# A change to a kernel

A Trainium2 kernel in raw Bass. Each change is traced through the code before it is run; then its result is given, and at the end why.

## The inputs

From the reference program:

~~~python
kernel_name = 'mk_sandwich_d1_jaxref_r4_667b44'
~~~

The reference program's inputs, by name, type and shape:

~~~text
L0_attn_x: float32 [2, 2048, 256]
L0_attn_Wq: float32 [1024, 256]
L0_attn_Wk: float32 [1024, 256]
L0_attn_Wv: float32 [1024, 256]
L0_attn_Wa: float32 [1024, 256]
L0_attn_ba: float32 [1024]
L0_attn_Wb: float32 [16, 256]
L0_attn_bb: float32 [16]
L0_attn_Wg: float32 [16, 256]
L0_attn_bg: float32 [16]
L0_attn_WaR: float32 [1024, 256]
L0_attn_baR: float32 [1024]
L0_attn_Wo: float32 [256, 1024]
L0_attn_ln_w: float32 [256]
L0_attn_ln_b: float32 [256]
L0_ffn_router_w: float32 [64, 256]
L0_ffn_e_bias: float32 [64]
L0_ffn_Wg: float32 [64, 256, 128]
L0_ffn_Wu: float32 [64, 256, 128]
L0_ffn_Wd: float32 [64, 128, 256]
L0_ffn_SWg: float32 [256, 256]
L0_ffn_SWu: float32 [256, 256]
L0_ffn_SWd: float32 [256, 256]
~~~

## The kernel

This version passes the check below. Parts that the changes do not touch are left out, as marked.

~~~python
import collections
from contextlib import ExitStack
import concourse.bass as bass
from concourse import mybir
ALU = mybir.AluOpType
ACT = mybir.ActivationFunctionType
F32 = mybir.dt.float32
AX_X = mybir.AxisListType.X
P = 128
C = 64
NB = 6
NW = 2
Q = 32
EPS = 1e-5
K_TINY = 1e-24
STREAMS = [(0, 0), (0, 1), (1, 0), (1, 1)]
# ... lines 17 to 28 left out
SMALL = {"V": "act", "KT": "act", "A": "dve", "PQ": "dve", "RQ": "dve", "Z": "act", "X": "act",
         "KS": "dve", "KR": "act", "U": "act", "PR": "dve", "W": "act", "O": "out", "SU": "dve", "RU": "dve",
# ... lines 31 to 33 left out
def order_of_jobs(n, chunks):
# ... lines 35 to 37 left out
    ends = [("A", f"{g}{h}") for g, h in STREAMS] * front
    if n < 0:
        return ends + two("V")
    jobs = [("XT", "")] * front + two("KS") + two("a") * front + two("KR") + two("r") * front + [("BG", "")] * front
    jobs += [("RT", "")] + [("PQ", str(i)) for i in range(4)] + two("k") * front + [("RL", "")] + two("RQ")
    jobs += [("KT", f"{g}{h}") for g in range(2) for h in range(2)] + two("q") * front + [("SG", "")]
    jobs += two("Z") + two("X") + two("U") + two("PR") + two("SU") + two("NS") * front + two("O") + [("SD", "")]
    jobs += two("W") + two("RU") + ends + [("RK", "")] * route + [("OUT", "")] + two("V") * front
    return jobs
class Order:
    def __init__(self, chunks):
        self.chunks = chunks
        self.engine, self.emptied, self.done, self.before = {}, {}, {}, {}
        for table, banks in ((SMALL, NB), (WIDE, NW)):
# ... lines 52 to 54 left out
            for p, (n, kind, name) in enumerate(mine):
                seen[table[kind]] += 1
                signalled += kind != "O"
                self.engine[n, name] = ("" if table is SMALL else "front_", table[kind])
                self.done[n, name] = (p, signalled)
                self.before[n, name] = (mine[p - banks][0], mine[p - banks][2]) if p >= banks else None
                self.emptied[n, name] = seen[table[kind]]
    def bank(self, t, n, name):
        p = self.done[n, name][0]
        return t.ps[p % NB] if self.engine[n, name][0] == "" else t.ps[NB + p % NW]
# ... lines 65 to 76 left out
def wait_done(eng, t, o, n, name):
    eng.wait_ge(t.sem["front_mm" if o.engine[n, name][0] else "mm_done"], o.done[n, name][1])
def wait_emptied(eng, t, o, n, name):
    front, engine = o.engine[n, name]
    if engine == "out":
        eng.wait_ge(t.sem["out_emptied"], o.emptied[n, name])
    else:
        eng.wait_ge(t.sem["front_" + engine if front else engine + "_emptied"], o.emptied[n, name])
# ... lines 85 to 89 left out
def alloc_shared(nc, ctx):
# ... lines 91 to 94 left out
    t.ps = [ctx.enter_context(nc.psum_tensor(f"bank{i}", [P, 512], F32)) for i in range(8)]
    names = ["consts_loaded", "x_loaded", "x_res_loaded",
             "mm_done", "front_mm", "dve_emptied", "act_emptied", "out_emptied", "front_dve", "front_act",
# ... lines 98 to 100 left out
             "N_ready", "T_ready", "inv_s_ready", "inv_r_ready", "B_ready", "BR_ready", "O_begun", "O_done",
# ... lines 102 to 110 left out
    t.sem, t.sems = semaphores(nc, ctx, names)
# ... lines 112 to 139 left out
def alloc_attention(nc, ctx, t):
# ... lines 141 to 144 left out
    t.wo = sb("wo", [P, 8, 256])
    t.wbg = sb("wbg", [P, 2, 2, 16])
    t.gate_bias = sb("gate_bias", [P, 2, 8])
    t.bg_bias = sb("bg_bias", [P, 2, 16])
# ... lines 149 to 154 left out
    t.ones_pair = sb("ones_pair", [P, P])
    t.blank = sb("blank", [P, ROW])
    t.S, t.R = sb("S", [P, 16, C]), sb("R", [P, 16, C])
# ... lines 158 to 166 left out
    t.kplus_both = sb("kplus", [P, 2, 1024])
    t.kplus = [t.kplus_both[:, g, :].rearrange("p (u n) -> p u n", n=C) for g in range(2)]
    t.kminus = [t.c[:, 0, :, :], t.c[:, 1, :, :]]
    t.pq = sb("pq", [P, 2, 16, C])
    t.rqplus = sb("rqplus", [P, 16, C])
    t.V, t.KRt = sb("V", [P, 16, C]), sb("KRt", [P, 16, C])
    t.bgz = sb("bgz", [P, 2, 16])
    t.beta = [sb(f"beta{i}", [P, 2, 16]) for i in range(2)]
    t.L = [sb("L_s", [P, 16, C]), sb("L_r", [P, 16, C])]
    t.T, t.N, t.Z = (sb(n, [P, 32, Q]) for n in ("T", "N", "Z"))
    t.D = t.T
    t.tri, t.step = sb("tri", [P, Q, Q]), sb("step", [P, 256])
    t.inv = [sb("inv_s", [P, 16, C]), sb("inv_r", [P, 16, C])]
    t.pqT = sb("pqT", [P, 16, 2, C])
    t.rqT = sb("rqT", [P, 16, C])
    t.kT = [sb("kT_s", [P, 16, C]), sb("kT_r", [P, 16, C])]
    t.B, t.U = sb("B", [P, 16, C]), sb("U", [P, 16, C])
    t.BR = sb("BR", [P, 16, C])
# ... lines 185 to 199 left out
    t.sum0, t.sum1, t.row = ring("sum0_"), ring("sum1_"), ring("row")
    t.eps = ctx.enter_context(nc.sbuf_tensor("eps", [P, 1], F32))
    t.fin_stats = ctx.enter_context(nc.sbuf_tensor("fin_stats", [P, 4, 6], F32))
    t.fin_mv = ctx.enter_context(nc.sbuf_tensor("fin_mv", [P, 2, 4, 2], F32))
    t.fin_tmp = ctx.enter_context(nc.sbuf_tensor("fin_tmp", [P, 2, 2, 4], F32))
def bc(ap, n):
    p, u = ap.shape
    return ap.rearrange("p (u o) -> p u o", o=1).broadcast_to([p, u, n])
def over(ap, u):
    p, n = ap.shape
# ... lines 210 to 215 stand in the diff
    link(nc.vector.tensor_tensor(t.sfc[:], t.score[:], t.e_bias[:], ALU.add))
    for g in range(G):
        last = nc.vector.max(t.top[:, g, :], t.sfc[:, 8 * g:8 * g + 8])
    link(last)
    link(nc.vector.tensor_tensor(t.gsum[:], t.top[:, :, 0], t.top[:, :, 1], ALU.add))
def route_groups(nc, t, link):
    link(nc.vector.max(t.gtop[:], t.gsum[:]))
    link(nc.vector.memset(t.gtop[:, 4:8], BIG))
    link(nc.vector.match_replace(out=t.grep[:], in_to_replace=t.gtop[:], in_values=t.gsum[:], imm_value=-BIG))
    link(nc.vector.tensor_scalar(t.gmask[:], t.grep[:], -BIG, None, ALU.is_equal))
    link(nc.vector.tensor_tensor(t.sfc[:].rearrange("p (g e) -> p g e", e=8),
                                 t.sfc[:].rearrange("p (g e) -> p g e", e=8), bc(t.gmask[:], 8), ALU.mult))
# ... lines 228 to 238 left out
    before, after = t.pages[(n + 1) % 2], t.pages[n % 2]
# ... lines 240 to 259 left out
        ins = nc.vector.scalar_tensor_tensor(out=t.page_seen[:, i, :], in0=t.pages[n % 2][:], scalar=t.tile_of[:, i:i + 1],
                                             in1=t.page_seen[:, i, :], op0=ALU.is_le, op1=ALU.add)
# ... lines 262 to 267 left out
def scatter_row(nc, t, table, row, k):
    nc.gpsimd.indirect_dma_start(
        out=table, out_offset=bass.IndirectOffsetOnAxis(ap=t.place8_i[:, k:k + 1], axis=0),
# ... lines 271 to 281 left out
def shared_up(nc, t, ps):
    for w, at in ((t.shg, 0), (t.shu, 256)):
        for half in range(2):
            for kt in range(2):
                mm = nc.tensor.matmul(ps[:, at + P * half:at + P * half + P], w[:, kt, P * half:P * half + P],
                                      t.xfs[:, kt, :], start=(kt == 0), stop=(kt == 1))
    return mm
def shared_down(nc, t, ps):
    for half in range(2):
        mm = nc.tensor.matmul(ps[:, 0:256], t.sh_h[:, P * half:P * half + P], t.shd[:, half, :],
                              start=(half == 0), stop=(half == 1))
# ... lines 293 to 298 left out
def invert_steps(nc, t, link, begin, end):
    s = t.tri
    for k in range(begin, end):
        rest = Q - 1 - k
# ... lines 303 to 308 left out
        else:
            step = t.step[:, 0:k * rest].rearrange("p (c i) -> p c i", i=rest)
            link(nc.vector.tensor_tensor(step, s[:, 0:k, k:k + 1].broadcast_to([P, k, rest]), over(s[:, k, k + 1:Q], k), ALU.mult))
            link(nc.vector.tensor_tensor(s[:, 0:k, k + 1:Q], s[:, 0:k, k + 1:Q], step, ALU.add))
def norm_matmul(nc, t, ps, i):
    squares = t.tri[:].rearrange("p c i -> p (c i)")
    for m in range(2):
        mm = nc.tensor.matmul(ps[:, 256 * m:256 * m + 256], t.ones_pair[:, :],
                              squares[:, 512 * i + 256 * m:512 * i + 256 * m + 256], start=True, stop=True)
    return mm
def key_norms(nc, t, link, sums):
    link(nc.scalar.activation(sums, sums, ACT.Ln, bias=t.tiny[:, 1:2]))
    nc.scalar.activation(sums, sums, ACT.Exp, scale=-0.5).then_inc(t.sem["norm_ready"], 1)
# ... lines 322 to 328 stand in the diff
            mm = nc.tensor.matmul(dst, t.ones_pair[C * j:C * j + 1, C * j:C * j + C],
                                  t.bg_bias[C * j:C * j + 1, :, :].rearrange("p g u -> p (g u)")[:, b:32:2],
                                  start=False, stop=True)
    return mm
def gate_exp(nc, t, ps):
    return nc.scalar.activation(t.bgz[:].rearrange("p g u -> p (g u)"), ps[:, 0:32], ACT.Exp, scale=-1.0)
def row_coefficients(nc, t, beta):
    for g, h in STREAMS:
        half = slice(8 * h, 8 * h + 8)
        nc.gpsimd.tensor_tensor(t.L[g][:, half, :], bc(beta[:, g, half], C), over(t.neg_strict[:], 8),
                                ALU.mult).then_inc(t.sem["coef_ready"], 1)
def attention(nc, t, chunks, X, d):
    o = Order(chunks)
    with nc.Block() as block:
        half = [slice(8 * h, 8 * h + 8) for h in range(2)]
# ... lines 344 to 346 left out
        def _(sp):
            def blank_pages(n, begin, end):
                for i in range(begin, end):
                    sp.dma_start(d.table[P * i + 1:P * i + P + 1, :], t.blank[:, :]).then_inc(
                        t.sem[f"blank{n % 3}_stored"], 16)
            for n in range(chunks):
                front, route, ahead = flags(n)
                first = blank_before(n)
                sp.dma_start(d.acc1[P * n:P * n + P, :], t.blank[:, 0:256]).then_inc(t.sem["zero_stored"], 16)
                blank_pages(n, first, (3 * first + blank_before(n + 1)) // 4)
# ... lines 357 to 365 left out
                blank_pages(n, (3 * first + blank_before(n + 1)) // 4, (first + blank_before(n + 1)) // 2)
                sp.wait_ge(t.sem["N_ready"], n + 1)
                blank_pages(n, (first + blank_before(n + 1)) // 2, blank_before(n + 1))
# ... lines 369 to 373 left out
            for n in range(chunks - 3, chunks):
                wait_blank(sp, t, n)
            sp.wait_ge(t.sem["zero_stored"], 16 * (chunks + 1))
            sp.wait_ge(t.sem["x_res_loaded"], 32 * chunks)
            sp.wait_ge(t.sem["x2_stored"], 32 * chunks)
            sp.wait_ge(t.sem["sh_stored"], 32 * chunks)
        @block.tensor
        def _(pe):
            def begin(n, name):
# ... lines 383 to 397 stand in the diff
                        for j in range(2):
                            r = slice(C * j, C * j + C)
                            mm = nc.tensor.matmul(ps[r, C * i:C * i + C], lhsT(r, u), rhs(r, u),
                                                  start=(m == 0), stop=(m == len(pairs) - 1))
                return mm
            def units(n, name, h, pairs):
                products(begin(n, name), h, pairs).then_inc(t.sem["mm_done"], 1)
            def of(x):
                return lambda r, u: x[r, u, :]
            def projection(n, name, w, i):
                ps = begin(n, name)
                for m in range(4):
                    for kt in range(2):
                        hp = 4 * i + m
                        mm = nc.tensor.matmul(ps[:, P * m:P * m + P], w[:, kt, P * hp:P * hp + P],
                                              t.xnT[:, kt, :], start=(kt == 0), stop=(kt == 1))
# ... lines 414 to 428 stand in the diff
                                                      start=(kt == 0), stop=(kt == 1))
                    mm.then_inc(t.sem["mm_done"], 1)
            triangles(-1)
            values(-1)
            for n in range(chunks):
                front, route, ahead = flags(n)
                if front:
                    ps = begin(n, "XT")
                    need(pe, t, "xhat_ready", o.base("xhat_ready", n))
                    for kt in range(2):
# ... lines 439 to 453 stand in the diff
                    ps = begin(n, "BG")
                    gate_matmuls(nc, t, ps).then_inc(t.sem["front_mm"], 1)
                ps = begin(n, "RT")
                pe.wait_ge(t.sem["xf_ready"], n + 1)
                for kt in range(2):
                    mm = nc.tensor.transpose(ps[:, P * kt:P * kt + P], t.xrow[n % 2][:, P * kt:P * kt + P], t.ident[:, :])
                mm.then_inc(t.sem["front_mm"], 1)
                need(pe, t, "queries_made", o.base("queries_made", n))
                for i in range(4):
                    ps = begin(n, f"PQ{i}")
                    for m in range(4):
                        u = 4 * i + m
                        for j in range(2):
                            r = slice(C * j, C * j + C)
                            mm = nc.tensor.matmul(ps[r, 2 * C * m:2 * C * m + 2 * C], t.kminus[0][r, u, :],
                                                  t.pq[r, :, u, :], start=True, stop=True)
                    mm.then_inc(t.sem["mm_done"], 1)
# ... lines 471 to 473 left out
                ps = begin(n, "RL")
# ... lines 475 to 478 left out
                for h in range(2):
                    units(n, f"RQ{h}", h, [(of(t.kminus[1]), of(t.rqplus))])
                for g in range(2):
                    for h in range(2):
                        units(n, f"KT{g}{h}", h, [(of(t.kminus[g]), lambda r, u: t.eye[r, :])])
# ... lines 484 to 486 left out
                ps = begin(n, "SG")
                shared_up(nc, t, ps).then_inc(t.sem["front_mm"], 1)
                pe.wait_ge(t.sem["N_ready"], n + 1)
                for g in range(2):
                    ps = begin(n, f"Z{g}")
                    for u in range(16):
                        for j in range(2):
                            top, low = slice(C * j, C * j + Q), slice(C * j + Q, C * j + C)
                            mm = nc.tensor.matmul(ps[top, Q * u:Q * u + Q], t.L[g][low, u, 0:Q], t.N[low, 16 * g + u, :],
                                                  start=True, stop=True)
                    mm.then_inc(t.sem["mm_done"], 1)
                pe.wait_ge(t.sem["T_ready"], n + 1)
                for g in range(2):
                    wait_emptied(pe, t, o, n, f"Z{g}")
                    ps = begin(n, f"X{g}")
                    for u in range(16):
                        for j in range(2):
                            top = slice(C * j, C * j + Q)
                            mm = nc.tensor.matmul(ps[top, Q * u:Q * u + Q], t.T[top, 16 * g + u, :],
                                                  t.Z[top, 16 * g + u, :], start=True, stop=True)
                    mm.then_inc(t.sem["mm_done"], 1)
# ... lines 508 to 519 stand in the diff
                    pe.wait_ge(t.sem["keys_squared"], n + 1)
# ... lines 521 to 542 stand in the diff
                    triangles(n)
                if route:
                    ps = begin(n, "RK")
                    pe.wait_ge(t.sem["sel_ready"], o.base("sel_ready", n + 1))
                    rank_matmuls(nc, t, ps).then_inc(t.sem["front_mm"], 1)
                ps = begin(n, "OUT")
                for h in range(2):
                    wait_emptied(pe, t, o, n, f"O{h}")
                for hp in range(8):
                    both = t.V[:, 2 * hp:2 * hp + 2, :].rearrange("p b n -> p (b n)")
                    mm = nc.tensor.matmul(ps[:, 0:256], both, t.wo[:, hp, :], start=(hp == 0), stop=(hp == 7))
                mm.then_inc(t.sem["mm_done"], 1)
# ... lines 555 to 557 left out
        def _(dve):
# ... lines 559 to 563 left out
            def mm(n, name):
                wait_done(dve, t, o, n, name)
                return o.bank(t, n, name)
            def ln_stats(i, src):
                link(nc.vector.bn_stats(t.stats[:, i, :], src))
                nc.vector.bn_aggr(t.mv[:, i, :], t.stats[:, i, :]).then_inc(t.sem["ln_var_ready"], 1)
            def ln_apply(i, order, dst, src):
                dve.wait_ge(t.sem["ln_guess_ready"], order)
                dve.wait_ge(t.sem["ln_var_ready"], order)
                return nc.vector.tensor_scalar(dst, src, t.mv[:, i, 0:1], t.ln_tmp[:, i, 1:2],
                                               ALU.subtract, ALU.mult)
            def masked(n):
# ... lines 576 to 582 stand in the diff
                nc.vector.tensor_tensor_scan(t.c[:, gate, :, :].rearrange("p u n -> p (u n)"), t.restart[:],
                                             t.z[:, gate, :], 0.0, ALU.mult, ALU.add).then_inc(t.sem["scan_done"], 1)
            masked(-1)
            for n in range(chunks):
                front, route, ahead = flags(n)
                norms = o.base("ln_var_ready", n)
                dve.wait_ge(t.sem["act_diag"], 2 * n + 2)
                dve.wait_ge(t.sem["pool_diag"], 2 * n + 2)
                link(nc.vector.transpose(t.tri[:], t.D[:].rearrange("p n c -> p c n")))
                ln_stats(2, t.y[:, :])
# ... lines 593 to 596 left out
                nc.vector.tensor_tensor(t.y[:], t.x_res[:], t.y[:], ALU.add).then_inc(t.sem["x2_made"], 1)
                dve.wait_ge(t.sem["x2_made"], n + 1)
                ln_stats(3, t.y[:, :])
                if ahead:
                    dve.wait_ge(t.sem["x_loaded"], 32 * n + 32)
                    ln_stats(0, t.x_new[:, :])
                invert_steps(nc, t, link, 7, 11)
                if n >= 2:
                    wait_done(dve, t, o, n - 2, "RT")
                ln_apply(3, norms + 2, t.xrow[n % 2][:, 0:256], t.y[:, :]).then_inc(t.sem["xf_ready"], 1)
# ... lines 607 to 613 stand in the diff
                if ahead:
                    res = t.res[(n + 2) % 3]
                    ln_apply(0, norms + 3, res[:, :], t.x_new[:, :]).then_inc(t.sem["res_ready"], 1)
                    dve.wait_ge(t.sem["res_ready"], n + 1)
                    ln_stats(1, res[:, :])
                invert_steps(nc, t, link, 11, 15)
                for i in range(4):
                    ps = mm(n, f"PQ{i}")
                    nc.vector.tensor_tensor(t.pqT[:, 4 * i:4 * i + 4, :, :].rearrange("p u g n -> p u (g n)"),
# ... lines 623 to 625 left out
                if front:
                    wait_emptied(dve, t, o, n, "BG")
                    beta = t.beta[(n + 1) % 2]
                    link(nc.vector.tensor_scalar(beta[:], t.bgz[:], 1.0, None, ALU.add))
                    nc.vector.reciprocal(beta[:], beta[:]).then_inc(t.sem["beta_ready"], 1)
# ... lines 631 to 634 left out
                for h in range(2):
                    ps = mm(n, f"RQ{h}")
                    nc.vector.tensor_tensor(t.rqT[:, half[h], :], blk(ps[:, :]), over(t.pq_mask[:, 1, :], 8),
# ... lines 638 to 641 left out
                nc.vector.transpose(t.T[:].rearrange("p n c -> p c n"), t.tri[:]).then_inc(t.sem["T_ready"], 1)
                if front:
                    wait_done(dve, t, o, n, "KT11")
                    running_sum(n, 0)
                    running_sum(n, 1)
                dve.wait_ge(t.sem["sh_sig_ready"], n + 1)
                shared_hidden_on_vector(nc, t, link, mm(n, "SG")).then_inc(t.sem["front_dve"], 1)
                if route:
                    wait_emptied(dve, t, o, n, "RL")
                    route_scores(nc, t, link)
# ... lines 652 to 666 stand in the diff
                if front:
                    keys = t.k[:].rearrange("p u n -> p (u n)")
                    dve.wait_ge(t.sem["norm_ready"], n + 1)
                    link(nc.vector.tensor_tensor(keys, keys, t.tri[:].rearrange("p c i -> p (c i)"), ALU.mult))
                    dve.wait_ge(t.sem["dec_ready"], 2 * n + 2)
                    c2 = t.c[:].rearrange("p g u n -> p g (u n)")
                    nc.vector.tensor_tensor(c2, over(keys, 2), c2, ALU.mult)
                    nc.vector.tensor_tensor(t.kplus_both[:], over(keys, 2), t.z[:], ALU.mult).then_inc(t.sem["plus_made"], 1)
                    nc.vector.tensor_tensor(t.pq[:, 0, :, 1:C], t.k[:, :, 1:C], t.dec[:, 0, :, 0:C - 1], ALU.mult)
                    nc.vector.tensor_copy(t.pq[:, 0, :, 0:1], t.k[:, :, 0:1])
                dve.wait_ge(t.sem["O_begun"], n + 1)
                for h in range(2):
                    ps = mm(n, f"SU{h}")
                    nc.vector.tensor_tensor(t.S[:, half[h], :], blk(ps[:, :]), t.S[:, half[h], :],
                                            ALU.add).then_inc(t.sem["dve_emptied"], 1)
                wait_emptied(dve, t, o, n, "SU1")
                nc.vector.tensor_tensor(t.S[:], t.S[:], bc(t.dec_end[n % 2][:, 0, :], C),
                                        ALU.mult).then_inc(t.sem["states_ready"], 1)
                if front:
                    wait_emptied(dve, t, o, n, "q1")
                    nc.vector.tensor_tensor(t.pq[:, 1, :, :], t.q[:], t.dec[:, 0, :, :], ALU.mult)
                    nc.vector.tensor_tensor(t.rqplus[:], t.q[:], t.dec[:, 1, :, :], ALU.mult)
                    nc.vector.tensor_copy(t.dec_end[(n + 1) % 2][:], t.dec[:, :, :, C - 1]).then_inc(t.sem["queries_made"], 1)
                for h in range(2):
                    ps = mm(n, f"RU{h}")
                    nc.vector.tensor_tensor(t.R[:, half[h], :], blk(ps[:, :]), t.R[:, half[h], :],
                                            ALU.add).then_inc(t.sem["dve_emptied"], 1)
                wait_emptied(dve, t, o, n, "RU1")
                nc.vector.tensor_tensor(t.R[:], t.R[:], bc(t.dec_end[n % 2][:, 1, :], C),
# ... lines 696 to 711 left out
        def _(act):
# ... lines 713 to 717 left out
            def mm(n, name):
                wait_done(act, t, o, n, name)
                return o.bank(t, n, name)
            def empty(n, name, dst):
                ps = mm(n, name)
                nc.scalar.copy(dst, blk(ps[:, :])).then_inc(t.sem["act_emptied"], 1)
            def front_copy(n, name, dst):
                ps = mm(n, name)
                nc.scalar.copy(dst, blk(ps[:, :])).then_inc(t.sem["front_act"], 1)
# ... lines 727 to 731 left out
            def diagonal(n, g):
                wait_emptied(act, t, o, n, f"A{g}1")
                for q in (0, 2):
                    r = slice(Q * q, Q * q + Q)
                    ins = nc.scalar.copy(t.D[r, 16 * g:16 * g + 16, :], t.L[g][r, :, 0:Q])
# ... lines 737 to 752 left out
            def empty_values(n):
                for h in range(2):
                    empty(n, f"V{h}", t.V[:, half[h], :])
# ... lines 756 to 758 left out
            for n in range(chunks):
# ... lines 760 to 763 left out
                if front:
                    ps = mm(n, "XT")
                    for kt in range(2):
                        ins = nc.scalar.activation(t.xnT[:, kt, :], ps[:, P * kt:P * kt + P], ACT.Identity,
                                                   bias=t.lnb[:, kt:kt + 1], scale=t.lnw[:, kt:kt + 1])
                    ins.then_inc(t.sem["front_act"], 1)
                ln_guess(3, norms + 2)
                if ahead:
                    ln_guess(0, norms + 3)
# ... lines 773 to 779 stand in the diff
                    gate_exp(nc, t, mm(n, "BG")).then_inc(t.sem["front_act"], 1)
                    log_gate(n, 0)
                ps = mm(n, "RT")
                nc.scalar.copy(t.xfs[:], ps[:, 0:2 * P].rearrange("p (k n) -> p k n", n=P)).then_inc(t.sem["front_act"], 1)
                if ahead:
                    ln_guess(1, norms + 4)
                if front:
                    front_copy(n, "k0", t.k[:, half[0], :])
                    front_copy(n, "k1", t.k[:, half[1], :])
# ... lines 789 to 791 left out
                for g in range(2):
                    for h in range(2):
                        empty(n, f"KT{g}{h}", t.kT[g][:, half[h], :])
                if front:
                    front_copy(n, "q0", t.q[:, half[0], :])
                    front_copy(n, "q1", t.q[:, half[1], :])
# ... lines 798 to 801 left out
                def inverse_diagonal(q):
                    r = slice(Q * q, Q * q + Q)
                    return nc.scalar.copy(t.inv[0][r, :, Q * (q % 2):Q * (q % 2) + Q], t.N[r, 0:16, :])
                inverse_diagonal(0)
                inverse_diagonal(1)
                for g in range(2):
                    ps = mm(n, f"Z{g}")
                    for j in range(2):
                        r = slice(C * j, C * j + Q)
                        ins = nc.scalar.copy(t.Z[r, 16 * g:16 * g + 16, :], ps[r, :].rearrange("p (u n) -> p u n", n=Q))
# ... lines 812 to 814 left out
                for g in range(2):
                    ps = mm(n, f"X{g}")
                    for j in range(2):
                        r = slice(C * j, C * j + Q)
                        ins = nc.scalar.copy(t.inv[g][r, :, Q:2 * Q], ps[r, :].rearrange("p (u n) -> p u n", n=Q))
                    ins.then_inc(t.sem["act_emptied"], 1)
                if front:
                    tri = t.tri[:].rearrange("p c i -> p (c i)")
                    act.wait_ge(t.sem["T_ready"], n + 1)
                    wait_emptied(act, t, o, n, "k1")
# ... lines 825 to 831 stand in the diff
                    for i in range(2):
                        ps = mm(n, f"NS{i}")
                        nc.scalar.activation(tri[:, 512 * i:512 * i + 512], ps[:, :], ACT.Relu,
                                             bias=t.tiny[:, 0:1]).then_inc(t.sem["front_act"], 1)
                    wait_emptied(act, t, o, n, "NS1")
                    key_norms(nc, t, link, tri)
                ps = mm(n, "SD")
                need(act, t, "sh_stored", 32 * n)
                nc.scalar.copy(t.sh_y[:], ps[:, 0:256]).then_inc(t.sem["front_act"], 1)
# ... lines 841 to 850 stand in the diff
                    empty_values(n)
        @block.gpsimd
        def _(pool):
            def diagonal(n):
                for g in range(2):
                    wait_emptied(pool, t, o, n, f"A{g}1")
                    for q in (1, 3):
                        r = slice(Q * q, Q * q + Q)
                        ins = nc.gpsimd.tensor_copy(t.D[r, 16 * g:16 * g + 16, :], t.L[g][r, :, Q:2 * Q])
# ... lines 860 to 862 left out
            for n in range(chunks):
# ... lines 864 to 878 left out
                for q in range(4):
                    r = slice(Q * q, Q * q + Q)
                    ins = nc.gpsimd.tensor_copy(t.inv[1][r, :, Q * (q % 2):Q * (q % 2) + Q], t.N[r, 16:32, :])
                ins.then_inc(t.sem["inv_r_ready"], 1)
                pool.wait_ge(t.sem["inv_r_ready"], n + 1)
                if front:
                    wait_done(pool, t, o, n, "Z1")
                    pool.wait_ge(t.sem["beta_ready"], n + 1)
                    row_coefficients(nc, t, t.beta[(n + 1) % 2])
                if n >= 2:
                    pool.wait_ge(t.sem["BR_ready"], 2 * n + 1)
                    scatter_row(nc, t, d.table, t.xrow[(n - 1) % 2], 5)
                    pool.wait_ge(t.sem["BR_ready"], 2 * n + 2)
                    scatter_row(nc, t, d.table, t.xrow[(n - 1) % 2], 6)
                    pool.wait_ge(t.sem["O_begun"], n + 1)
# ... lines 894 to 897 left out
def first_front(nc, t, X, d, consts, late):
    with nc.Block() as block:
        half = [slice(8 * h, 8 * h + 8) for h in range(2)]
        @block.sync
        def _(sp):
# ... lines 903 to 906 left out
            for dst, src in consts:
                sp.dma_start(dst, src).then_inc(t.sem["consts_loaded"], 16)
            for dst, src in late:
                sp.dma_start(dst, src).then_inc(t.sem["late_loaded"], 16)
# ... lines 911 to 914 left out
        def _(pool):
# ... lines 916 to 922 left out
            nc.gpsimd.memset(t.S[:], 0.0)
# ... lines 924 to 931 left out
            nc.gpsimd.memset(t.R[:], 0.0)
            nc.gpsimd.memset(t.y[:], 0.0)
            nc.gpsimd.memset(t.x_res[:], 0.0)
            nc.gpsimd.memset(t.inv[0][:], 0.0)
            nc.gpsimd.memset(t.inv[1][:], 0.0)
# ... lines 937 to 941 left out
            row_coefficients(nc, t, t.beta[0])
            pool.wait_ge(t.sem["key_ready"], 1)
            for g in range(2):
                pool.wait_ge(t.sem["dec_ready"], g + 1)
                nc.gpsimd.tensor_tensor(t.kminus[g][:], t.k[:], t.c[:, g, :, :], ALU.mult)
                nc.gpsimd.tensor_tensor(t.kplus[g][:], t.k[:], t.dec[:, g, :, :], ALU.mult)
            nc.gpsimd.tensor_copy(t.pq[:, 0, :, 0:1], t.k[:, :, 0:1])
            nc.gpsimd.tensor_tensor(t.pq[:, 0, :, 1:C], t.k[:, :, 1:C], t.dec[:, 0, :, 0:C - 1], ALU.mult)
            pool.wait_ge(t.sem["front_act"], 3)
            nc.gpsimd.tensor_tensor(t.pq[:, 1, :, :], t.q[:], t.dec[:, 0, :, :], ALU.mult)
            nc.gpsimd.tensor_tensor(t.rqplus[:], t.q[:], t.dec[:, 1, :, :], ALU.mult)
        @block.vector
        def _(dve):
# ... lines 955 to 961 left out
            for i, (src, dst) in enumerate(((t.x_new, t.res[0]), (t.res[0], t.xhat), (t.xrow[1], t.res[1]), (t.res[1], t.xhat))):
# ... lines 963 to 968 left out
                ins = nc.vector.tensor_scalar(dst[:, :], src[:, 0:256], t.mv[:, i, 0:1], t.ln_tmp[:, i, 1:2],
# ... lines 970 to 976 left out
            for gate in range(2):
                for i in range(2):
                    dve.wait_ge(t.sem["front_mm"], 1 + 2 * gate + i + 1)
                    nc.vector.tensor_tensor(
                        t.z[:, gate, 512 * i:512 * i + 512].rearrange("p (m n) -> p m n", n=P),
                        t.ps[2 * gate + i][:, :].rearrange("p (m n) -> p m n", n=P),
                        bc(t.gate_bias[:, gate, 4 * i:4 * i + 4], P), ALU.add).then_inc(t.sem["front_dve"], 1)
# ... lines 984 to 990 left out
            link(nc.vector.tensor_scalar(t.beta[0][:], t.bgz[:], 1.0, None, ALU.add))
            nc.vector.reciprocal(t.beta[0][:], t.beta[0][:]).then_inc(t.sem["beta_ready"], 1)
# ... lines 993 to 998 left out
        def _(pe):
# ... lines 1000 to 1005 left out
            for f, w in enumerate((t.wa, t.war, t.wk)):
# ... lines 1007 to 1027 left out
        def _(act):
# ... lines 1029 to 1053 left out
            for h in range(2):
                act.wait_ge(t.sem["front_mm"], 5 + h + 1)
                ins = nc.scalar.copy(t.k[:, half[h], :], blk(t.ps[4 + h][:, :]))
            ins.then_inc(t.sem["front_act"], 1)
            for h in range(2):
                act.wait_ge(t.sem["front_mm"], 7 + h + 1)
                ins = nc.scalar.copy(t.q[:, half[h], :], blk(t.ps[6 + h][:, :]))
# ... lines 1061 to 1074 left out
def last_tile(nc, t, d, chunks):
    before, row = t.xrow[(chunks - 1) % 2], t.xrow[chunks % 2]
    with nc.Block() as block:
# ... lines 1078 to 1082 left out
        def _(dve):
# ... lines 1084 to 1088 left out
            def layernorm(i, order, dst, src):
# ... lines 1090 to 1093 left out
                return nc.vector.tensor_scalar(dst, src, t.mv[:, i, 0:1], t.ln_tmp[:, i, 1:2], ALU.subtract, ALU.mult)
# ... lines 1095 to 1115 left out
        def _(act):
# ... lines 1117 to 1130 left out
            nc.scalar.copy(t.xfs[:], t.ps[0][:, 0:2 * P].rearrange("p (k n) -> p k n", n=P)).then_inc(
# ... lines 1132 to 1141 left out
            nc.scalar.copy(t.sh_y[:], t.ps[5][:, 0:256]).then_inc(t.sem["sh_ready"], 1)
# ... lines 1143 to 1172 left out
def experts(nc, t, d):
    T_bank, gu_bank, hT_bank, y_bank = (0, 1), (2, 3, 4), 5, (6, 7)
    with nc.Block() as block:
# ... lines 1176 to 1183 left out
        def _(pool):
            for i in range(TILES):
# ... lines 1186 to 1188 left out
                nc.gpsimd.indirect_dma_start(
                    out=(d.acc0, d.acc1)[i % 2],
                    out_offset=bass.IndirectOffsetOnAxis(ap=t.to_row[i % 8][:, 0:1], axis=0),
# ... lines 1192 to 1195 left out
        def _(pe):
            expert = {}
            def transpose(i):
                pe.wait_ge(t.sem[f"row_loaded{i % X_RING}"], 16 * (i // X_RING + 1))
                if i >= 2:
                    pe.wait_ge(t.sem["xT_ready"], i - 1)
                for kt in range(2):
                    mm = nc.tensor.transpose(t.ps[T_bank[i % 2]][:, P * kt:P * kt + P],
                                             t.x_slot[i % X_RING][:, P * kt:P * kt + P], t.ident[:, :])
                mm.then_inc(t.sem["xT_done"], 1)
            def weights(i, begin, n):
                return t.w[:, bass.ds(expert[i], 1), begin:begin + n].rearrange("p o k -> p (o k)")
            def gate_up(i):
# ... lines 1209 to 1213 left out
                for begin, n in ((0, P + 1), (P + 1, P)):
                    for kt in range(2):
                        mm = nc.tensor.matmul(ps[:, begin:begin + n], t.xT_slot[i % 3][:, P * kt:P * kt + P],
                                              weights(i, 257 * kt + begin, n), start=(kt == 0), stop=(kt == 1))
# ... lines 1218 to 1242 left out
        def _(act):
# ... lines 1244 to 1248 left out
            def copy_x(i):
# ... lines 1250 to 1252 left out
                nc.scalar.copy(t.xT_slot[i % 3][:, :], t.ps[T_bank[i % 2]][:, 0:256]).then_inc(t.sem["xT_ready"], 1)
# ... lines 1254 to 1261 left out
            def copy_h(i):
# ... lines 1263 to 1265 left out
                nc.scalar.copy(t.hT_slot[i % 3][:, :], t.ps[hT_bank][:, 0:P]).then_inc(t.sem["hT_ready"], 1)
# ... lines 1267 to 1299 left out
def finish(nc, t, d, out, blocks):
    out_rows = out.rearrange("b t d -> (b t) d").rearrange("(n p m) d -> n p m d", p=P, m=4)
    with nc.Block() as block:
        @block.sync
        def _(sp):
            for b in range(blocks):
                if b >= 4:
                    sp.wait_ge(t.sem[f"out_stored{b % 4}"], 16 * (b // 4))
                for dst, src in ((t.sum0, d.acc0), (t.sum1, d.acc1), (t.row, d.x2_rows)):
                    rows = src[P:, :].rearrange("(n p m) k -> n p m k", p=P, m=4)
                    sp.dma_start(dst[b % 4][:], rows[b]).then_inc(t.sem[f"row_loaded{b % 4}"], 16)
# ... lines 1311 to 1365 left out
def row_block(rows, n, s):
    begin = P + 2048 * s + C * (n - 1) if n else C * s
    return rows[begin:begin + C, :]
def program(nc, a, out):
# ... lines 1370 to 1381 left out
    with ExitStack() as whole:
        t = alloc_shared(nc, whole)
        alloc_tail(nc, whole, t)
        with ExitStack() as ctx:
            alloc_attention(nc, ctx, t)
            consts = [(t.lnw[:], a["lnw"]), (t.lnb[:], a["lnb"]), (t.ident[:], a["ident"]), (t.wa[:], a["wa"]),
                      (t.gate_bias[:], a["gate_bias"]), (t.war[:], a["war"]), (t.wk[:], a["wk"]), (t.wq[:], a["wq"]),
                      (t.bg_bias[:], a["bg_bias"])]
            late = [(t.wv[:], a["wv"]), (t.wo[:], a["wo"]), (t.wbg[:], a["wbg"]),
                    (t.eye[:], a["eye"]), (t.neg_strict[:], a["neg_strict"]), (t.ones_pair[:], a["ones_pair"]),
# ... lines 1392 to 1398 left out
        weights = whole.enter_context(ExitStack())
# ... lines 1400 to 1405 left out
        alloc_finish(nc, whole, t)
        finish(nc, t, d, out, blocks)
        clear(nc, t.sems)
def layouts(np, d):
    def f(name):
        return np.asarray(d[name])
    def kt(w):
        return w.T.reshape(2, P, -1).transpose(1, 0, 2)
    a = {}
    a["x"] = f("L0_attn_x")
# ... lines 1416 to 1422 stand in the diff
    gb = np.stack([f("L0_attn_ba"), f("L0_attn_baR")]).reshape(2, 8, P)
    a["gate_bias"] = gb.transpose(2, 0, 1)
    b2 = np.stack([f("L0_attn_bb"), f("L0_attn_bg")]).reshape(2, 8, 2).transpose(2, 0, 1)
    a["bg_bias"] = np.broadcast_to(b2[:, None, :, :, None], (2, C, 2, 8, 2)).reshape(P, 2, 16)
    a["lnw"], a["lnb"] = f("L0_attn_ln_w").reshape(2, P).T, f("L0_attn_ln_b").reshape(2, P).T
    a["rw"] = f("L0_ffn_router_w").T.reshape(2, P, E).transpose(1, 0, 2)
    a["e_bias"] = np.broadcast_to(f("L0_ffn_e_bias")[None, :], (P, E))
    for n, s in (("shg", "SWg"), ("shu", "SWu"), ("shd", "SWd")):
        a[n] = f("L0_ffn_" + s).reshape(2, P, 256).transpose(1, 0, 2)
    rw = f("L0_ffn_router_w").reshape(E, 2, P, 1)
    gate, up = (f("L0_ffn_W" + n).reshape(E, 2, P, P) for n in "gu")
    pack = np.concatenate([rw, gate, up], axis=3).transpose(0, 2, 1, 3).reshape(E, P, 2 * 257)
    a["wpack"] = np.concatenate([pack, f("L0_ffn_Wd")], axis=2)
    rows = np.arange(P)
    a["upper"] = (rows[:, None] < rows[None, :]).astype(np.float32) - 1
    a["row_id"] = (P - C + rows % C + 2048 * (rows // C))[:, None].astype(np.float32)
    tiles = 3 * rows[:, None] + np.arange(3)[None, :]
    a["tile_of"] = tiles.astype(np.float32)
    a["blank"] = np.concatenate([0 * np.ones((P, 256)), rows[:, None].astype(np.int32).view(np.float32),
                                 0 * rows[:, None]], axis=1).astype(np.float32)
    r, c = np.arange(C)[:, None], np.arange(C)[None, :]
    two = lambda m: np.concatenate([m, m]).astype(np.float32)
    a["ident"] = np.eye(P, dtype=np.float32)
    a["eye"] = two(r == c)
    a["neg_strict"] = -two(r > c)
    a["ones_pair"] = np.kron(np.eye(2), np.ones((C, C))).astype(np.float32)
    a["pq_mask"] = np.stack([two(r < c), two(r <= c)], axis=1)
    return {k: np.ascontiguousarray(v) for k, v in a.items()}
# ... lines 1451 to 1464 left out
~~~

## The check

Each version is built for the chip and then run in the instruction-level simulator with its race detector on. The run must end, and the outputs must be finite and agree with the reference within bounds. A version can fail by a data race, a semaphore race, a deadlock, NaN or inf, wrong values, a read of memory that it has not written, or a refusal by the build. The simulator fills memory that was never written with NaN and refuses most reads of bytes that still belong to an earlier tile.

## Change 1, to the kernel above

~~~diff
--- before.py
+++ after.py
@@ -210,6 +210,10 @@
     return ap.rearrange("p (o n) -> p o n", o=1).broadcast_to([p, u, n])
 def blk(ap):
     return ap.rearrange("p (u n) -> p u n", n=C)
+def even_odd(x, h):
+    return x[:, h:16:2, :]
+def by_pair(x, h):
+    return x.rearrange("p (a s b) n -> p a s b n", s=2, b=2)[:, :, h, :, :]
 def route_scores(nc, t, link):
     link(nc.vector.tensor_scalar(t.score[:], t.score[:], 1.0, None, ALU.add))
     link(nc.vector.reciprocal(t.score[:], t.score[:]))
@@ -322,7 +326,7 @@
 def gate_matmuls(nc, t, ps):
     for b in range(2):
         for j in range(2):
-            r = slice(C * j, C * j + C)
+            r = slice(C * (j ^ b), C * (j ^ b) + C)
             dst = ps[r, b:32 + b:2]
             for kt in range(2):
                 nc.tensor.matmul(dst, t.xnT[:, kt, C * b:C * b + C], t.wbg[:, kt, j, :], start=(kt == 0), stop=False)
@@ -383,15 +387,29 @@
                 if o.before[n, name]:
                     wait_emptied(pe, t, o, *o.before[n, name])
                 return o.bank(t, n, name)
-            def accumulate(ps, h, pairs, first=False, last=False):
-                for i, u in enumerate(range(8 * h, 8 * h + 8)):
+            def four(banks, unit, pairs, first=True, last=True, whole=False):
+                for i in range(8):
                     for m, (lhsT, rhs) in enumerate(pairs):
-                        for j in range(2):
-                            r = slice(C * j, C * j + C)
-                            mm = nc.tensor.matmul(ps[r, C * i:C * i + C], lhsT(r, u), rhs(r, u),
-                                                  start=(first and i == 0 and m == 0),
-                                                  stop=(last and i == 7 and m == len(pairs) - 1))
-                return mm
+                        begin, end = m == 0, m == len(pairs) - 1
+                        if whole:
+                            begin, end = first and i == 0 and begin, last and i == 7 and end
+                        for s in range(2):
+                            u = unit(i, s)
+                            for j in range(2):
+                                r, to = slice(C * j, C * j + C), slice(C * (j ^ s), C * (j ^ s) + C)
+                                mm = nc.tensor.matmul(banks[s][to, C * i:C * i + C], lhsT(r, u), rhs(r, u),
+                                                      start=begin, stop=end)
+                            if s == 0:
+                                ins = mm
+                return ins, mm
+            def odd_unit(i, s):
+                return 2 * i + s
+            def pair_unit(i, s):
+                return 4 * (i // 2) + 2 * s + i % 2
+            def crossed(n, name, pairs):
+                banks = [begin(n, f"{name}0"), begin(n, f"{name}1")]
+                for ins in four(banks, odd_unit, pairs):
+                    ins.then_inc(t.sem["mm_done"], 1)
             def products(ps, h, pairs):
                 for i, u in enumerate(range(8 * h, 8 * h + 8)):
                     for m, (lhsT, rhs) in enumerate(pairs):
@@ -414,15 +432,15 @@
                 mm.then_inc(t.sem["front_mm"], 1)
             def triangles(n):
                 need(pe, t, "plus_made", o.base("plus_made", n + 1))
-                for g, h in STREAMS:
-                    units(n, f"A{g}{h}", h, [(of(t.kplus[g]), of(t.kminus[g]))])
+                for g in range(2):
+                    crossed(n, f"A{g}", [(of(t.kplus[g]), of(t.kminus[g]))])
             def values(n):
                 for h in range(2):
                     ps = begin(n, f"V{h}")
                     for b in range(2):
                         for kt in range(2):
                             for j in range(2):
-                                r = slice(C * j, C * j + C)
+                                r = slice(C * (j ^ b), C * (j ^ b) + C)
                                 dst = ps[r, :].rearrange("p (m b d) -> p m b d", b=2, d=C)[:, :, b, :]
                                 mm = nc.tensor.matmul(dst, t.xnT[:, kt, C * b:C * b + C],
                                                       t.wv[:, kt, j, 256 * h:256 * h + 256],
@@ -439,15 +457,13 @@
                         mm = nc.tensor.transpose(ps[:, P * kt:P * kt + P], t.xhat[:, P * kt:P * kt + P], t.ident[:, :])
                     mm.then_inc(t.sem["front_mm"], 1)
                 need(pe, t, "states_ready", 2 * n - 1)
-                for h in range(2):
-                    units(n, f"KS{h}", h, [(of(t.kplus[0]), of(t.S))])
+                crossed(n, "KS", [(of(t.kplus[0]), of(t.S))])
                 if front:
                     wait_emptied(pe, t, o, n, "XT")
                     for i in range(2):
                         projection(n, f"a{i}", t.wa, i)
                 need(pe, t, "states_ready", 2 * n)
-                for h in range(2):
-                    units(n, f"KR{h}", h, [(of(t.kplus[1]), of(t.R))])
+                crossed(n, "KR", [(of(t.kplus[1]), of(t.R))])
                 if front:
                     for i in range(2):
                         projection(n, f"r{i}", t.war, i)
@@ -508,12 +524,10 @@
                 pe.wait_ge(t.sem["B_ready"], n + 1)
                 wait_emptied(pe, t, o, n, "X0")
                 pe.wait_ge(t.sem["inv_s_ready"], n + 1)
-                for h in range(2):
-                    units(n, f"U{h}", h, [(of(t.inv[0]), of(t.B))])
-                for h in range(2):
-                    wait_emptied(pe, t, o, n, f"U{h}")
-                    units(n, f"PR{h}", h, [(lambda r, u: t.pq[r, 0, u, :], of(t.S)),
-                                           (lambda r, u: t.pqT[r, u, 0, :], of(t.U))])
+                crossed(n, "U", [(of(t.inv[0]), of(t.B))])
+                wait_emptied(pe, t, o, n, "U1")
+                crossed(n, "PR", [(lambda r, u: t.pq[r, 0, u, :], of(t.S)),
+                                  (lambda r, u: t.pqT[r, u, 0, :], of(t.U))])
                 for h in range(2):
                     units(n, f"SU{h}", h, [(of(t.kT[0]), of(t.U))])
                 if front:
@@ -521,22 +535,20 @@
                     for i in range(2):
                         ps = begin(n, f"NS{i}")
                         norm_matmul(nc, t, ps, i).then_inc(t.sem["front_mm"], 1)
-                for h in range(2):
-                    ins = accumulate(begin(n, f"O{h}"), h, [(of(t.S), lambda r, u: t.pq[r, 1, u, :]),
-                                                            (of(t.R), of(t.rqplus)),
-                                                            (of(t.U), lambda r, u: t.pqT[r, u, 1, :])], first=True)
-                ins.then_inc(t.sem["O_begun"], 1)
+                O = [begin(n, "O0"), begin(n, "O1")]
+                ins = four(O, pair_unit, [(of(t.S), lambda r, u: t.pq[r, 1, u, :]), (of(t.R), of(t.rqplus)),
+                                          (of(t.U), lambda r, u: t.pqT[r, u, 1, :])], last=False, whole=True)
+                ins[1].then_inc(t.sem["O_begun"], 1)
                 ps = begin(n, "SD")
                 wait_emptied(pe, t, o, n, "SG")
                 shared_down(nc, t, ps).then_inc(t.sem["front_mm"], 1)
                 wait_emptied(pe, t, o, n, "X1")
                 pe.wait_ge(t.sem["inv_r_ready"], n + 1)
-                for h in range(2):
-                    pe.wait_ge(t.sem["BR_ready"], 2 * n + h + 1)
-                    units(n, f"W{h}", h, [(of(t.inv[1]), of(t.BR))])
-                for h in range(2):
-                    wait_emptied(pe, t, o, n, f"W{h}")
-                    accumulate(o.bank(t, n, f"O{h}"), h, [(of(t.B), of(t.rqT))], last=True).then_inc(t.sem["O_done"], 1)
+                pe.wait_ge(t.sem["BR_ready"], 2 * n + 2)
+                crossed(n, "W", [(of(t.inv[1]), of(t.BR))])
+                wait_emptied(pe, t, o, n, "W1")
+                for ins in four(O, pair_unit, [(of(t.B), of(t.rqT))], first=False, whole=True):
+                    ins.then_inc(t.sem["O_done"], 1)
                 for h in range(2):
                     units(n, f"RU{h}", h, [(of(t.kT[1]), of(t.B))])
                 if front:
@@ -576,7 +588,7 @@
                 dve.wait_ge(t.sem["coef_ready"], o.base("coef_ready", n + 1))
                 for g, h in STREAMS:
                     ps = mm(n, f"A{g}{h}")
-                    nc.vector.tensor_tensor(t.L[g][:, half[h], :], blk(ps[:, :]), t.L[g][:, half[h], :],
+                    nc.vector.tensor_tensor(even_odd(t.L[g], h), blk(ps[:, :]), even_odd(t.L[g], h),
                                             ALU.mult).then_inc(t.sem["dve_emptied"], 1)
             def running_sum(n, gate):
                 dve.wait_ge(t.sem["log_ready"], 2 * n + gate + 1)
@@ -607,7 +619,7 @@
                 wait_emptied(dve, t, o, n - 1, "V1")
                 for h in range(2):
                     ps = mm(n, f"KS{h}")
-                    nc.vector.tensor_tensor(t.B[:, half[h], :], t.V[:, half[h], :], blk(ps[:, :]),
+                    nc.vector.tensor_tensor(even_odd(t.B, h), even_odd(t.V, h), blk(ps[:, :]),
                                             ALU.subtract).then_inc(t.sem["dve_emptied"], 1)
                 wait_emptied(dve, t, o, n, "KS1")
                 nc.vector.tensor_tensor(t.B[:], t.B[:], bc(t.beta[n % 2][:, 0, :], C), ALU.mult).then_inc(t.sem["B_ready"], 1)
@@ -652,15 +664,15 @@
                     route_groups(nc, t, link)
                     route_best(nc, t, link)
                 for h in range(2):
-                    r, rest = t.BR[:, half[h], :], t.KRt[:, half[h], :]
+                    r, rest = even_odd(t.BR, h), even_odd(t.KRt, h)
                     ps = mm(n, f"PR{h}")
-                    nc.vector.tensor_tensor(r, t.V[:, half[h], :], blk(ps[:, :]),
+                    nc.vector.tensor_tensor(r, even_odd(t.V, h), blk(ps[:, :]),
                                             ALU.subtract).then_inc(t.sem["dve_emptied"], 1)
                     wait_emptied(dve, t, o, n, f"PR{h}")
                     link(nc.vector.tensor_scalar(r, r, -1.0, 1.0, ALU.max, ALU.min))
                     wait_emptied(dve, t, o, n, "KR1")
                     link(nc.vector.tensor_tensor(r, r, rest, ALU.subtract))
-                    nc.vector.tensor_tensor(r, r, bc(t.beta[n % 2][:, 1, half[h]], C), ALU.mult).then_inc(t.sem["BR_ready"], 1)
+                    nc.vector.tensor_tensor(r, r, bc(t.beta[n % 2][:, 1, h:16:2], C), ALU.mult).then_inc(t.sem["BR_ready"], 1)
                 if route:
                     dve.wait_ge(t.sem["sel_ready"], o.base("sel_ready", n + 1))
                     route_weights(nc, t, link, t.xrow[n % 2])
@@ -773,7 +785,7 @@
                 if front:
                     exp_gate(n, 0)
                 for h in range(2):
-                    empty(n, f"KR{h}", t.KRt[:, half[h], :])
+                    empty(n, f"KR{h}", even_odd(t.KRt, h))
                 if front:
                     exp_gate(n, 1)
                     need(act, t, "beta_ready", n)
@@ -825,7 +837,7 @@
                     nc.scalar.activation(tri, t.k[:].rearrange("p u n -> p (u n)"),
                                          ACT.Square).then_inc(t.sem["keys_squared"], 1)
                 for h in range(2):
-                    empty(n, f"U{h}", t.U[:, half[h], :])
+                    empty(n, f"U{h}", even_odd(t.U, h))
                 if front:
                     decays(n, 0)
                     decays(n, 1)
@@ -841,10 +853,10 @@
                 wait_emptied(act, t, o, n, "SD")
                 act.sem_inc(t.sem["sh_ready"], 1)
                 for h in range(2):
-                    empty(n, f"W{h}", t.B[:, half[h], :])
+                    empty(n, f"W{h}", even_odd(t.B, h))
                 for h in range(2):
                     act.wait_ge(t.sem["O_done"], 2 * n + h + 1)
-                    nc.scalar.copy(t.V[:, half[h], :], blk(o.bank(t, n, f"O{h}")[:, :])).then_inc(t.sem["out_emptied"], 1)
+                    nc.scalar.copy(by_pair(t.V[:], h), o.bank(t, n, f"O{h}")[:, :].rearrange("p (a b n) -> p a b n", b=2, n=C)).then_inc(t.sem["out_emptied"], 1)
                 if front:
                     diagonal(n, 0)
                     diagonal(n, 1)
@@ -1416,7 +1428,9 @@
     a["wq"], a["wk"], a["wa"], a["war"] = (kt(f("L0_attn_" + n)) for n in ("Wq", "Wk", "Wa", "WaR"))
     wv = kt(f("L0_attn_Wv")).reshape(P, 2, 8, 2, C)
     a["wv"] = wv.transpose(0, 1, 3, 2, 4).reshape(P, 2, 2, 512)
-    a["wo"] = f("L0_attn_Wo").T.reshape(8, P, 256).transpose(1, 0, 2)
+    wo = f("L0_attn_Wo").T.reshape(4, 2, P, 256)
+    wo = np.stack([wo[:, 0], np.roll(wo[:, 1], C, axis=1)], axis=1).reshape(8, P, 256)
+    a["wo"] = wo.transpose(1, 0, 2)
     bg = np.stack([f("L0_attn_Wb"), f("L0_attn_Wg")])
     bg = bg.reshape(2, 8, 2, 2, P)
     a["wbg"] = bg.transpose(4, 3, 2, 0, 1).reshape(P, 2, 2, 16)
~~~

### Trace

1. Hunks in order.
 - Helpers: `even_odd` (units h, h+2, …) and `by_pair` (units 4a+2h+b).
 - `gate_matmuls`: output half becomes `j ^ b`.
 - `accumulate` goes; `four`, `odd_unit`, `pair_unit` and `crossed` come in.
 - A, KS, KR, U, PR, W go through `crossed`; V's output half becomes `j ^ b`; O goes through `four` with `pair_unit`.
 - Waits: one on `U1`, one on `BR_ready` 2n+2, one on `W1`.
 - DVE: L, B, BR, KRt, V and beta are sliced by parity.
 - ACT: KRt, U, B by parity, and V from O by pair.
 - Host: `wo` has alternate blocks rolled by C.

2. Is the unit-to-bank mapping the same in producer and consumer? `odd_unit(i, s)` = 2i+s goes to `banks[s]`, columns C*i. For s=1, i=0, 3, 7 these are units 1, 7, 15 at columns 0, 192, 448. `x[:, h:16:2, :]` with h=1 lists units 1, 3, …, 15 against `blk` slots 0..7, so i=3 meets unit 7. Every `crossed` result (A, KS, KR, U, PR, W) is read by `even_odd` or an equivalent stride.

3. Which half holds head j? `projection` puts weight block hp on all 128 rows, so k and q hold the features of head parity j at half j for every u=2hp+b; kplus, kminus, pq and rqplus inherit that, and S and R have feature rows too. A = kplus·kminus lands at `j ^ s`, where s=u%2=b. L therefore has odd units swapped.

4. Does the multiplier of L match? Beta comes from `gate_matmuls`: batch b is written to columns `ps[r, b:32 + b:2]`, half `j ^ b`, so odd units are swapped. The bias matmul reads row C*j, which `bg_bias` fills for head j, and uses the same `dst`. `row_coefficients` multiplies beta by `neg_strict`, equal in both halves. Beta and A agree. The first-chunk gate matmuls are in lines left out and are not guessed at.

5. B = V − KS. V with b=1 goes to `j ^ b`, KS of unit 2i+1 to `j ^ 1`: equal, and beta too. The layout is (m, b, d) within bank h, so the unchanged `empty(n, f"V{h}", t.V[:, half[h], :])` still stores u=8h+2m+b.

6. U reads `inv[0]` and B at physical half p. For odd units p holds head p^1 and the output goes to p^1, the head's own half. Inversion stays inside one half and one unit (Z reads `low`, writes `top` of the same C*j), so swapping halves does not disturb it. U is unswapped, as `pqT` and `kT` are, both from unchanged `ps[r, …]` or `products` matmuls. SU with kT[0] and U lands on feature rows of head j, matching S.

7. PR: both terms, (pq, S) and (pqT, U), have unswapped inputs and a swapped output; it is subtracted from swapped V, then swapped KRt, then scaled by `beta[:, 1, h:16:2]`. BR is swapped; W un-swaps it into B; RU and the last O term read unswapped B with kT[1] and rqT.

8. O: `pair_unit(i, s)` = 4*(i//2)+2s+i%2. i=0: units 0 and 2; i=3: units 5 and 7; i=7: units 13 and 15. Here s is the parity of hp=u//2. Column slot 2a+b equals i, as in `rearrange("p (a b n) -> p a b n", b=2, n=C)`; `by_pair` selects u=4a+2h+b. Odd hp blocks have value halves exchanged, and `np.roll(wo[:, 1], C, axis=1)` exchanges the 64-row halves of exactly hp=1, 3, 5, 7. OUT contracts consistent rows.

9. Do start flags destroy sums? The Trainium skill on PSUM states that a start matmul clears the written bits of its bank in the quadrants it writes. In PR, unit i's two terms finish before i+1 starts on the same bank and half. In O, `whole=True` gives start only at i=0, m=0, once for each of the four bank-halves; later columns find clear bits and overwrite, then add. The second call has `first=False`, so it adds. In V and BG with b=1, a new start clears only bits of already finished b=0 columns; data stays.

10. Could two row tiles write one bank and quadrant at once? In bank s, half `j ^ s` comes only from row half j. Bank 0 takes 0→0 and 64→64; bank 1 takes 0→64 and 64→0. No quadrant of a bank gets both row tiles within a crossed job. V and the main gate matmuls use all 128 rows; between bias matmuls of different row position on one half stands a full-row matmul.

11. Semaphores. `crossed` increments `mm_done` on the last s=0 matmul, then on the last s=1 matmul, matching name0, name1 in `order_of_jobs`. The Trainium skill on TensorE states that matmuls complete in program order, so the first increment covers all of bank 0; PE then writes only bank 1 while bank 0 is read. O_done rises in the order s=0, s=1, which ACT expects as 2n+h+1. `ins[1]` for O_begun is the final matmul, after every S read.

12. Does taking two banks first create a cycle? With six banks and the printed small jobs: U0/U1 follow KT10/KT11, PR0/PR1 follow Z0/Z1, O0/O1 follow U0/U1, W0/W1 follow PR0/PR1, A00/A01 follow O0/O1, A10/A11 follow W0/W1, KS0/KS1 follow A01/A10, KR0/KR1 follow A11/OUT. No second bank's predecessor is emptied by work needing the first of the pair. Waiting for `BR_ready` 2n+2 needs no PE job later than PR0 and PR1, already issued.

13. Merged waits: `U1` and `W1` are later increments on ACT's own in-order count, so they include `U0` and `W0`. That matters, as each half-copy now touches units all over the buffer. B overwritten by W: U's reads of B precede W's `mm_done`. V overwritten by O: DVE's reads precede BR_ready 2n+2, which PE awaits before W and hence O_done. L: `coef_ready` is awaited once before all four streams, so a parity slice spanning both coefficient halves is covered.

14. Legality: K=64, M=64 at row 64 and column 0 has starts in the allowed set; Z already uses differing row and column starts. `by_pair` has three free dims. `bc` on a stride-2 slice splits off a unit dim only. Inside `four`, `begin` is a local boolean and is never called there.

15. Weighing: no fault emerged. The riskiest new access is O into V by pair with rolled weights; `np.roll(wo[:, 1], C, axis=1)` closes it. Remaining doubt is the left-out first-chunk gate code. The forecast is a pass.

Verdict before the run: it passes the check (chance of passing: 88 in 100).

### Result

The version failed with a data race.

~~~text
PsumBankConflict: PSUM bank conflict (core 0): PE WRITE(bank2) and the earlier PE WRITE(bank2) both use PSUM bank 2, partitions 64-95, and nothing orders them: the earlier instruction is PE instruction #72 and engine PE is only synchronized with PE instructions through #34. PSUM collision: two Tensor Engine matmuls from different row tiles (stationary operands at SBUF partitions 64 and 0, tiling mode 32x64) write the same PSUM bank quadrant (partitions 64-127 and 64-127) without ordering. The PE array runs different row tiles of one tiling mode concurrently; on trn2 this is NRT error 1004 (PSUM_COLLISION) at 4 or more fp32 columns per matmul and silently wrong sums at 1-2 columns.
Prior Instruction I-260 :  PE Matmult out=[dt.float32@bank2_set+32768:[[512, 64], [2, 16]]] in=[dt.float32@bg_bias_set+2048:[[32, 1], [2, 16]], dt.float32@ones_pair_set+8256:[[128, 1], [1, 64]]] start_tensor_calc=False stop_tensor_calc=True tile_size=(32, 64) tile_position=(64, 64) 
Current Instruction I-263 :  PE Matmult out=[dt.float32@bank2_set+32769:[[512, 64], [2, 16]]] in=[dt.float32@bg_bias_set+1:[[32, 1], [2, 16]], dt.float32@ones_pair_set:[[128, 1], [1, 64]]] start_tensor_calc=False stop_tensor_calc=True tile_size=(32, 64) tile_position=(0, 64) 
~~~

## Trying a fix

The message names two bias matmuls of `gate_matmuls` in bank2, both writing partitions 64-127. I-260 is b=0, j=1, with its stationary at partition 64. I-263 is b=1, j=0, with its stationary at 0 and its output at +32769. Changing the output half to `j ^ b` left the operands at row `C * j`, so one bank half meets both 32x64 row tiles. The checker takes no order from the full-row matmuls between them, on which step 10 relied. One repair is to keep one row position per output half, with head j's bias there. Swapping heads for odd units in the host's `bg_bias` lets both operands start at `r.start` and keeps the crossed output. In the other printed crossed jobs each bank half takes one row half, and `begin` separates jobs.

~~~diff
--- before.py
+++ after.py
@@ -331,6 +331,6 @@
             for kt in range(2):
                 nc.tensor.matmul(dst, t.xnT[:, kt, C * b:C * b + C], t.wbg[:, kt, j, :], start=(kt == 0), stop=False)
-            mm = nc.tensor.matmul(dst, t.ones_pair[C * j:C * j + 1, C * j:C * j + C],
-                                  t.bg_bias[C * j:C * j + 1, :, :].rearrange("p g u -> p (g u)")[:, b:32:2],
+            mm = nc.tensor.matmul(dst, t.ones_pair[r.start:r.start + 1, r],
+                                  t.bg_bias[r.start:r.start + 1, :, :].rearrange("p g u -> p (g u)")[:, b:32:2],
                                   start=False, stop=True)
     return mm
@@ -1438,5 +1438,6 @@
     a["gate_bias"] = gb.transpose(2, 0, 1)
     b2 = np.stack([f("L0_attn_bb"), f("L0_attn_bg")]).reshape(2, 8, 2).transpose(2, 0, 1)
-    a["bg_bias"] = np.broadcast_to(b2[:, None, :, :, None], (2, C, 2, 8, 2)).reshape(P, 2, 16)
+    b2 = np.stack([b2, b2[::-1]], axis=3)
+    a["bg_bias"] = np.broadcast_to(b2[:, None, :, :, :], (2, C, 2, 8, 2)).reshape(P, 2, 16)
     a["lnw"], a["lnb"] = f("L0_attn_ln_w").reshape(2, P).T, f("L0_attn_ln_b").reshape(2, P).T
     a["rw"] = f("L0_ffn_router_w").T.reshape(2, P, E).transpose(1, 0, 2)
~~~

Bias row tile 0 now writes only half 0 and row tile 64 only half 64, as before the change. For b=1 the stacked reverse places head `p ^ 1` in half p, so head j's bias meets head j's gate sums. Matmul count, shapes and waits stay the same. The risks are a left-out reader of `bg_bias` that expects the old layout and a later fault that this stop hid; the other crossed jobs trace cleanly, so a pass is likely. Chance of passing: 88 in 100.

The patched version passed the check.

The pass confirms that `gate_matmuls` is clean with its bias row on the output half, and that no left-out reader of `bg_bias` upset the checked outputs; the patched version was not run on a chip. The patch cures the fault: the two row tiles no longer meet in one bank half, and no wait is added. It gives up none of the change. No run tested the kernel hunk or the host hunk alone.

## Why change 1 failed

The rule is in the message and in the Trainium skill on PSUM: different row tiles of one tiling mode may not write one bank quadrant unordered. Before the change both the bias operands and the output half started at `C * j`, so each half met one row tile. By the code, b=1, j=1 of the failing version repeats the fault on half 0; the run stopped before reaching it.

On a chip, unordered row tiles at 16 columns would give error 1004. Here two full-row matmuls stand between the pair. The checker takes no order from them, and whether they keep the pair apart on a chip was not tried, so chip harm is unclear.

The trace in hindsight. Step 10 went wrong. It reached the exact pair and closed it with "between bias matmuls of different row position on one half stands a full-row matmul". That fact is right: two such matmuls, kt=0 and kt=1, stand there. But it was assumed without any rule that they order the two row tiles. The skill asks software to synchronize different row tiles on one bank, and no semaphore wait stands inside `gate_matmuls`.

Step 4 read the bias only for values and missed that its row no longer equals its output half. Step 14 checked K=64 tiles but not the K=1 bias tile.

Step 15 placed its remaining doubt in the unprinted first-chunk gate code. The stop was indeed at such a call: the message names `bank2`, while the `BG` job in `attention` signals `front_mm` and so uses only `t.ps[6]` or `t.ps[7]`. But `gate_matmuls` itself is printed, so the pair could be read without the left-out lines, and "no fault emerged" was false. The unit mappings of step 2 hold, and so do the six-bank predecessors of step 12 for chunks after the first. In chunk 0, which follows only the six jobs of n=-1, KS0/KS1 follow A00/A01 and KR0/KR1 follow A10/A11, and no cycle arises there either. The patched version leaves both as they were.

To carry over. When a change alters which output partitions go with which operand partitions of a matmul, list row tile and output quadrant for every small-K matmul, bias rows included. Two different row tiles of one tiling mode that write one bank quadrant need an explicit order, and a full-row matmul between them should not be counted as one.
